# A change to a kernel

A Trainium2 kernel in raw Bass. Each change is traced through the code before it is run; then its result is given, and at the end why.

## The inputs

From the reference program:

~~~python
kernel_name = 'mk_gps_d1_gnn_r16_8e442d'
~~~

The reference program's inputs, by name, type and shape:

~~~text
x: float32 [3125, 256]
src: int32 [50000]
dst: int32 [50000]
edge_type_3: int32 [50000]
L0_gnn_conv_w: float32 [3, 3, 256, 256]
L0_gnn_gru_wih: float32 [3, 768, 256]
L0_gnn_gru_whh: float32 [3, 768, 256]
L0_gnn_gru_bih: float32 [3, 768]
L0_gnn_gru_bhh: float32 [3, 768]
L0_gnn_ln_gamma: float32 [256]
L0_gnn_ln_beta: float32 [256]
L0_mix_Wqkv: float32 [768, 256]
L0_mix_bqkv: float32 [768]
L0_mix_Wproj: float32 [256, 256]
L0_mix_bproj: float32 [256]
L0_mix_temperature: float32 [1, 8, 1, 1]
L0_ffn_Wg: float32 [256, 8]
L0_ffn_bg: float32 [8]
L0_ffn_W1: float32 [8, 256, 1024]
L0_ffn_b1: float32 [8, 1024]
L0_ffn_W2: float32 [8, 1024, 256]
L0_ffn_b2: float32 [8, 256]
~~~

## The kernel

This version passes the check below. Parts that the changes do not touch are left out, as marked.

~~~python
import concourse.bass as bass
from concourse import mybir
from contextlib import ExitStack
import math
F32 = mybir.dt.float32
F16 = mybir.dt.float16
BF16 = mybir.dt.bfloat16
I16 = mybir.dt.int16
I32 = mybir.dt.int32
ALU = mybir.AluOpType
ACT = mybir.ActivationFunctionType
AX = mybir.AxisListType
N, C, E = 3125, 256, 50000
STEPS, TYPES = 3, 3
P = 128
KC = C // P
PT = 112
TILES = 28
NP = PT * TILES
GW = 4 * PT
GROUPS = NP // GW
LAST = N - PT * (TILES - 1)
# ... lines 23 to 28 left out
EB = 4
# ... lines 30 to 41 left out
MOST = (N - 1) // DT + 1
HEADS, HD = 8, 32
ND = HD // 2 + 1
FEAT = ND * HD + HD + 1
FCH = (FEAT + P - 1) // P
FP = FCH * P
VD = HD + 1
SC = float(HD) ** 0.25
XPT, HID = 8, 1024
HC = HID // P
ST = 2 * P
# ... lines 53 to 59 stand in the diff
        count[0] += 1
        ins.then_inc(sem, 1)
        eng.wait_ge(sem, base + count[0])
        return count[0]
    return step
def scoped(nc, ctx):
    mine = []
    def sem(name):
        mine.append(nc.alloc_semaphore(name))
        return mine[-1]
# ... lines 70 to 73 left out
    return sem
def gps_layer_kernel(nc, A):
    def sb(name, shape, dt=F32):
        return nc.alloc_sbuf_tensor(name, shape, dt)
    sem = nc.alloc_semaphore
    out = A["out"]
    table0 = nc.dram_tensor("xn_rows", [NP, 2 * C], F16).ap()
    tables = [table0] + [nc.dram_tensor(f"h_rows{s}", [TYPES * NP, 2 * C], F16).ap() for s in (1, 2)]
# ... lines 82 to 89 stand in the diff
    bases = sb("bases", [1, NB], I32)
    idx0 = sb("idx0", [P, NCH], I32)
    idx1 = sb("idx1", [P, NCH], I32)
    tab = sb("tab", [1, 2], I32)
    main_at = sb("main_at", [1, NB], I32)
    shift = sb("shift", [P, 1])
    iota_keys = sb("iota_keys", [P, NKEY], F16)
    s_z = sem("const_zeroed")
    s_c = sem("const_ready")
    cdve = sem("const_dve")
    iota_d = sb("iota_d", [P, DT], I32)
    with nc.Block() as block:
        @block.gpsimd
        def _(e):
            e.memset(ident[:, :], 0.0).then_inc(s_z, 1)
            e.wait_ge(s_z, 1)
            e.affine_select(out=ident[:, :], in_=ident[:, :], compare_op=ALU.not_equal, fill=1.0,
                            base=0, pattern=[[-1, P]], channel_multiplier=1).then_inc(s_c, 1)
            e.memset(ones[:, :], 1.0).then_inc(s_c, 1)
            e.iota(iota_d[:, :], [[1, DT]], base=0, channel_multiplier=0).then_inc(s_c, 1)
        @block.vector
        def _(e):
            e.wait_ge(s_c, 3)
            for t in range(TYPES):
                e.tensor_scalar(iota_keys[:, t * DT:(t + 1) * DT], iota_d[:, :], TYPEKEY * t, None, ALU.add).then_inc(cdve, 1)
            e.wait_ge(cdve, 3)
    edge_tables(nc, A, ones, keys, bases, main_at, shift, idx0, idx1, tab)
    with nc.sbuf_tensor("acc_mix", [PT, TILES, C], F32) as acc:
        with nc.sbuf_tensor("xnT", [P, KC, NP], F32) as xnT:
# ... lines 119 to 126 stand in the diff
        def sb(name, shape, dt=F32):
            return ctx.enter_context(nc.sbuf_tensor(name, shape, dt))
        def ps(name, shape):
            return ctx.enter_context(nc.psum_tensor(name, shape, F32))
        ei = sb("ei", [P, 3, EB, P], I32)
        ef = sb("ef", [P, 3, EB, P])
        rows = sb("rows", [P, 3, EB, P])
# ... lines 134 to 139 left out
        late = sb("e_late", [1, NG])
        most = sb("e_most", [1, 5])
        most_i = sb("e_most_i", [1, 1], I32)
# ... lines 143 to 146 left out
        e_set, e_in, e_io, e_d, e_row, e_t, e_lim, e_pl, e_low, e_pb = (sem(f"edge_{n}") for n in (
            "set", "loaded", "iota", "dve", "rows", "turned", "limits", "limits_turned", "lows", "lows_spread"))
        e_flag, e_pf = sem("edge_flag"), sem("edge_flag_spread")
        with nc.Block() as block:
# ... lines 151 to 161 left out
            def _(e):
                e.memset(anti[:, :], 0.0).then_inc(e_io, 1)
                e.wait_ge(e_io, 1)
                e.affine_select(out=anti[:, :], in_=anti[:, :], compare_op=ALU.not_equal, fill=1.0,
                                base=1 - P, pattern=[[1, P]], channel_multiplier=1).then_inc(e_io, 1)
            @block.vector
            def _(e):
# ... lines 169 to 177 left out
                e.tensor_copy(rows[:, 0, :, :], ef[:, 0, :, :]).then_inc(e_row, 1)
                e.scalar_tensor_tensor(out=rows[:, 1, :, :], in0=ef[:, 2, :, :], scalar=float(NP), in1=ef[:, 0, :, :], op0=ALU.mult, op1=ALU.add).then_inc(e_row, 1)
# ... lines 180 to 182 left out
                e.tensor_scalar(rows[:, 2, :, :], ef[:, 2, :, :], -1.0, None, ALU.add).then_inc(e_row, 1)
# ... lines 184 to 194 left out
                e.tensor_copy(low3[:, :].rearrange("a (b c) -> a b c", c=BATCH), low[:, :].unsqueeze(2).to_broadcast([1, NB, BATCH])).then_inc(e_low, 1)
# ... lines 196 to 210 left out
                e.sem_inc(e_flag, 1)
# ... lines 212 to 224 left out
            def _(e):
                e.wait_ge(e_row, 3)
                e.wait_ge(e_io, 2)
                for k in range(3):
                    for b in range(EB):
                        last = e.matmul(pt[k][:, EB - 1 - b, :], rows[:, k, b, :], anti[:, :], start=True, stop=True)
                    last.then_inc(e_t, 1)
                e.wait_ge(e_lim, 2)
                for k in range(2):
                    for b in range(EB):
                        last = e.matmul(pl[k][:, (EB - 1 - b) * P:(EB - b) * P], lim[:, k, b:b + 1], anti[:, :], start=True, stop=True)
                    last.then_inc(e_pl, 1)
                e.wait_ge(e_low, 1)
                e.matmul(pb[:, :], ones[0:1, 0:P], low3[:, :], start=True, stop=True).then_inc(e_pb, 1)
                e.wait_ge(e_flag, 1)
                e.matmul(pf[:, :], ones[0:1, 0:P], most[:, 4:5], start=True, stop=True).then_inc(e_pf, 1)
def normalise(nc, tag, acc, xnT, ident, load=None, rows=None, cols=None):
    with ExitStack() as ctx:
        sem = scoped(nc, ctx)
# ... lines 244 to 248 left out
        xr = ctx.enter_context(nc.sbuf_tensor(f"{tag}_xr", [PT, 2, C], F32))
        pt = [ctx.enter_context(nc.psum_tensor(f"{tag}_pt{i}", [P, KC, 256], F32)) for i in range(2)]
        n_z, n_in, n_d, n_v, n_s, n_x, n_t, n_c, n_o, n_g, n_l, n_b = (sem(f"norm_{tag}_{n}") for n in (
            "zeroed", "loaded", "dve", "var", "std", "rows", "turned", "copied", "stored", "high", "low", "stats"))
        with nc.Block() as block:
            @block.vector
            def _(e):
                if load is not None:
                    e.memset(acc[:, TILES - 1, :], 0.0).then_inc(n_z, 1)
                    e.wait_ge(n_in, 32)
                with e.Fori(0, TILES) as i:
                    e.bn_stats(stats[:, bass.ds(i, 1), :].rearrange("p a c -> p (a c)"), acc[:, bass.ds(i, 1), :].rearrange("p a c -> p (a c)")).then_inc(n_b, 1)
# ... lines 261 to 266 left out
                e.sem_inc(n_v, 1)
                e.wait_ge(n_s, 1)
                step(e.reciprocal(rstd[:, :], std[:, :]))
                with e.Fori(0, TILES // 2) as pair:
                    i = pair * 2
                    for b in range(2):
                        e.wait_ge(n_t, i + b + 1)
                        e.tensor_scalar(xr[:, b, :], acc[:, bass.ds(i + b, 1), :].rearrange("p a c -> p (a c)"),
                                        mv[:, bass.ds(i + b, 1), 0], rstd[:, bass.ds(i + b, 1)],
                                        ALU.subtract, ALU.mult).then_inc(n_x, 1)
                        if rows is not None:
                            e.wait_ge(n_g, i + b + 1)
                            e.tensor_tensor(gm[:, bass.ds(i + b, 1), C:2 * C].rearrange("p a c -> p (a c)"), xr[:, b, :],
                                            gm[:, bass.ds(i + b, 1), 0:C].rearrange("p a c -> p (a c)"), ALU.subtract).then_inc(n_l, 1)
            @block.scalar
            def _(e):
                e.wait_ge(n_v, 1)
                e.activation(std[:, :], rstd[:, :], ACT.Sqrt).then_inc(n_s, 1)
                with e.Fori(0, TILES // 2) as pair:
                    i = pair * 2
                    for b in range(2):
                        e.wait_ge(n_x, i + b + 1)
                        if rows is not None:
                            e.activation(gm[:, bass.ds(i + b, 1), 0:C].rearrange("p a c -> p (a c)"), xr[:, b, :], ACT.Copy).then_inc(n_g, 1)
                        e.wait_ge(n_t, i + b + 3)
                        e.activation(xnT[:, :, bass.ds((i + b) * PT, PT)], pt[b][:, :, 0:PT], ACT.Copy).then_inc(n_c, 1)
            @block.tensor
            def _(e):
                e.sem_inc(n_c, 2)
                e.sem_inc(n_t, 2)
                with e.Fori(0, TILES // 2) as pair:
                    i = pair * 2
                    for b in range(2):
                        e.wait_ge(n_x, i + b + 1)
                        e.wait_ge(n_c, i + b + 1)
                        for k in range(KC):
                            last = e.transpose(pt[b][:, k, 0:PT], xr[:, b, k * P:(k + 1) * P], ident[0:PT, 0:PT])
                        last.then_inc(n_t, 1)
            @block.sync
            def _(e):
                if load is not None:
                    n = PT * (TILES - 1)
                    e.dma_start(acc[:, 0:TILES - 1, :], load[0:n, :].rearrange("(i p) c -> p i c", p=PT)).then_inc(n_in, 16)
                    e.wait_ge(n_z, 1)
                    e.dma_start(acc[0:LAST, TILES - 1, :], load[n:N, :]).then_inc(n_in, 16)
                    for i in range(0, TILES, 7):
                        e.wait_ge(n_l, i + 7)
                        e.dma_start(rows[i * PT:(i + 7) * PT, :].rearrange("(i p) c -> p i c", p=PT), gm[:, i:i + 7, :]).then_inc(n_o, 16)
# ... lines 315 to 325 left out
def mix_moments(nc, A, xnT, ident, ones, m_parts, qT):
    with ExitStack() as ctx:
        sem = scoped(nc, ctx)
        def sb(name, shape, dt=F32):
            return ctx.enter_context(nc.sbuf_tensor(f"mk_{name}", shape, dt))
        def ps(name, shape):
            return ctx.enter_context(nc.psum_tensor(f"mk_{name}", shape, F32))
# ... lines 333 to 343 left out
        part = [sb(f"part{i}", [3, 2 * C], BF16) for i in range(3)]
# ... lines 345 to 368 left out
        S = {n: sem(f"mk_{n}") for n in ("in", "zero", "mask", "set", "biased", "bq_sum", "bq", "q_sum", "q_out", "q_norm", "q_root", "q_dve", "q_spread", "q_new", "q_hi", "q_lo",
# ... lines 370 to 376 left out
        with nc.Block() as block:
# ... lines 378 to 529 left out
            def _(e):
# ... lines 531 to 533 left out
                e.sem_inc(S["set"], 1)
# ... lines 535 to 598 left out
                def features(i, h):
# ... lines 600 to 602 left out
                    W = HD + HD // 2
                    turned = bass.AP(x[0:n, :, :].tensor, x[0:n, h:h + 1, :].offset, [list(a[0]), [W, 2], [1, ND], [1, HD]])
# ... lines 605 to 645 left out
def mix_queries(nc, ident, m_parts, qT, yo):
    with ExitStack() as ctx:
        sem = scoped(nc, ctx)
        def sb(name, shape, dt=F32):
            return ctx.enter_context(nc.sbuf_tensor(f"mq_{name}", shape, dt))
        def ps(name, shape):
            return ctx.enter_context(nc.psum_tensor(f"mq_{name}", shape, F32))
# ... lines 653 to 668 left out
        py = [ps(f"py{b}", [PT, 4, 3, VD]) for b in range(2)]
        S = {n: sem(f"mq_{n}") for n in ("set", "ready", "a", "a_out", "b", "feat", "f_hi", "f_lo", "f_lo_pool", "y", "recip", "y_out")}
# ... lines 671 to 673 left out
        def rows(c):
# ... lines 675 to 819 left out
def mix_project(nc, A, acc, ident, ones, yo, acc_rows):
    with ExitStack() as ctx:
        sem = scoped(nc, ctx)
        def sb(name, shape, dt=F32):
            return ctx.enter_context(nc.sbuf_tensor(f"mp_{name}", shape, dt))
        def ps(name, shape):
            return ctx.enter_context(nc.psum_tensor(f"mp_{name}", shape, F32))
        wp = sb("wp", [P, KC, C])
        bp = sb("bp", [1, C])
        ys = [sb(f"ys{b}", [PT, C]) for b in range(2)]
# ... lines 830 to 832 left out
        S = {n: sem(f"mp_{n}") for n in ("in", "ys", "turned", "yT", "sum", "added", "parked")}
# ... lines 834 to 866 left out
                e.sem_inc(S["turned"], 2)
# ... lines 868 to 888 left out
                e.sem_inc(S["added"], 2)
# ... lines 890 to 892 left out
                    e.tensor_tensor(r, r, po[b][:, :], ALU.add).then_inc(S["added"], 1)
# ... lines 894 to 918 left out
NG = len(SIZES)
# ... lines 920 to 925 left out
def gnn(nc, A, tables, cols, idx0, idx1, keys, bases, main_at, shift, tab, iota_keys, ident, acc_rows, xf):
    with ExitStack() as ctx:
        sem = scoped(nc, ctx)
        def sb(name, shape, dt=F32):
            return ctx.enter_context(nc.sbuf_tensor(f"g_{name}", shape, dt))
        def ps(name, shape):
            return ctx.enter_context(nc.psum_tensor(f"g_{name}", shape, F32))
# ... lines 933 to 935 left out
        ring = sb("ring", [P, SLABS + 1, BATCH, 2 * C], F16)
# ... lines 937 to 947 left out
        base = sb("base", [P, KC, GW])
# ... lines 949 to 958 left out
        S = {n: sem(f"g_{n}") for n in ("w_in", "b_in", "set", "onehot", "batch", "added", "cleared", "pr", "pz", "pi", "ph", "r", "z", "t1", "t2", "n", "d",
                                        "dz", "hnew", "turn", "rows_hi", "rows_lo", "hsum", "zero", "scales", "moments", "spread", "levelled", "outer", "final", "rank", "product", "weights")}
# ... lines 961 to 968 left out
        V = [{n: sem(f"g{s}_pre_{n}") for n in ("idx", "paced", "onehot", "batch", "added", "now", "seen", "set", "done")} for s in range(STEPS)]
# ... lines 970 to 973 left out
        def last(s):
# ... lines 975 to 1050 left out
        def pe_unit(e, s, v):
            q = s * UNITS + v
            _, g, t, m = place(q)
            G, W = s * NG + g, width(g)
# ... lines 1055 to 1073 left out
        def pe_turn(e, s, v):
# ... lines 1075 to 1078 left out
            src = base_of(g) if last(s) else hn[:, t, :, :]
# ... lines 1080 to 1103 left out
        def act_unit(e, s, v):
            q = s * UNITS + v
            _, g, t, m = place(q)
            W = width(g)
# ... lines 1108 to 1119 left out
        def act_turn(e, s, v):
# ... lines 1121 to 1126 left out
            rows = rows16[n % 2]
            e.wait_ge(S["turn"], halves_before(n) + b + 1)
            e.activation(rows[:, 2 * b:2 * b + 2, 0:C], ptr[:, :, :], ACT.Copy).then_inc(S["rows_hi"], 1)
        def dve_pre(e, s):
# ... lines 1131 to 1135 left out
            idx = idx1 if s else idx0
            with e.Fori(0, rounds) as r:
                with e.Fori(0, number) as b:
                    e.tensor_copy(pre_idx[:, :], idx[:, bass.ds(b * BATCH + FIRST, BATCH)]).then_inc(V[s]["idx"], 1)
                    e.scalar_tensor_tensor(out=onehot[:, 0, :, :], in0=iota_keys[:, :].unsqueeze(1).to_broadcast([P, BATCH, NKEY]), scalar=pre_shift[:, 0:1],
                                           in1=keys[:, bass.ds(b * BATCH, BATCH)].unsqueeze(2).to_broadcast([P, BATCH, NKEY]), op0=ALU.add, op1=ALU.is_equal).then_inc(V[s]["onehot"], 1)
                    e.tensor_copy(pre_now[:, :], pre_at[0:1, bass.ds(b, 1)]).then_inc(V[s]["now"], 1)
# ... lines 1143 to 1146 left out
                    e.tensor_tensor(agg[:, :, bass.ds(o, DT)], agg[:, :, bass.ds(o, DT)], pagg[0][:, :, :], ALU.add).then_inc(V[s]["added"], 1)
# ... lines 1148 to 1157 left out
            e.tensor_tensor(agg[:, :, bass.ds(o, DT)], agg[:, :, bass.ds(o, DT)], pagg[b % BANKS][:, :, :], ALU.add).then_inc(S["added"], 1)
# ... lines 1159 to 1172 left out
        def dve_lo(e, s, v):
# ... lines 1174 to 1177 left out
            rows = rows16[n % 2]
# ... lines 1179 to 1230 left out
        def dve_reset_gate(e, s, v):
            q = s * UNITS + v
            _, g, t, m = place(q)
            W = width(g)
# ... lines 1235 to 1238 left out
            e.scalar_tensor_tensor(out=t1[:, 0:W], in0=ph[:, 0:W], scalar=bh[:, t, 4 + m:5 + m], in1=rT[:, 0:W], op0=ALU.add, op1=ALU.mult).then_inc(S["t1"], 1)
        def dve_candidate(e, s, v):
            q = s * UNITS + v
            W = width(place(q)[1])
# ... lines 1243 to 1245 left out
        def dve_difference(e, s, v):
            q = s * UNITS + v
            _, g, t, m = place(q)
            G, W = s * NG + g, width(g)
# ... lines 1250 to 1252 left out
            e.tensor_tensor(dT[:, 0:W], hT[G % 2][:, t, m, 0:W], nT[:, 0:W], ALU.subtract).then_inc(S["d"], 1)
        def dve_weigh(e, s, v):
            q = s * UNITS + v
            W = width(place(q)[1])
            e.wait_ge(S["d"], q + 1)
            e.wait_ge(S["z"], q + 1)
            e.tensor_tensor(dT[:, 0:W], dT[:, 0:W], zT[:, 0:W], ALU.mult).then_inc(S["dz"], 1)
        def dve_new(e, s, v):
            q = s * UNITS + v
            _, g, t, m = place(q)
            G, W = s * NG + g, width(g)
# ... lines 1264 to 1271 left out
            if last(s):
# ... lines 1273 to 1277 left out
                total = base_of(g)[:, m, 0:W]
                e.tensor_tensor(total, total, new, ALU.add).then_inc(S["hsum"], 1)
        with nc.Block() as block:
            @block.gpsimd
            def _(e):
                rounds, number = pre_rounds(e)
                for s in range(STEPS):
# ... lines 1285 to 1287 left out
                    with e.Fori(0, rounds) as r:
                        with e.Fori(0, number) as b:
                            e.wait_ge(V[s]["idx"], r * NB + b + 1)
                            e.sem_inc(V[s]["paced"], 1)
                            for c in range(BATCH):
                                e.indirect_dma_start(ring[:, SLABS, c, :], None, tables[s], bass.IndirectOffsetOnAxis(ap=pre_idx[:, c:c + 1], axis=0)).then_inc(pre_landed[s], 16)
                    idx = idx1 if s else idx0
                    for b in range(MB):
                        if s * MB + b >= SLABS:
                            e.wait_ge(S["batch"], s * MB + b - SLABS + 1)
                        for c in range(BATCH):
                            o = FIRST + (b + 1) * BATCH + c
                            e.indirect_dma_start(ring[:, b % SLABS, c, :], None, tables[s], bass.IndirectOffsetOnAxis(ap=idx[:, o:o + 1], axis=0)).then_inc(landed[b % SLABS], 16)
            @block.sync
            def _(e):
                def load_states(G):
# ... lines 1304 to 1309 left out
                    for t in range(TYPES):
                        src = cols[s][t] if s else cols[0]
                        if s:
                            e.wait_ge(col_store[t], 16 * ((s - 1) * NG + g + 1))
                        e.dma_start(hT[G % 2][:, t, :, 0:width(g)], src[:, :, node_at(g):node_at(g) + width(g)]).then_inc(h_in[G % 2], 16)
                def load_weights(s):
                    for t in range(TYPES):
# ... lines 1317 to 1326 left out
                        e.dma_start(wi, A["wihT"][t].rearrange("(k p) n -> p k n", p=P)).then_inc(w_type[t], 16)
                        e.dma_start(wm, A["convT"][t, s].rearrange("(k p) n -> p k n", p=P)).then_inc(w_type[t], 16)
# ... lines 1329 to 1331 left out
                e.dma_start(bi[:, :, :], A["bihT"]).then_inc(S["b_in"], 16)
                e.dma_start(bh[:, :, :], A["bhhT"]).then_inc(S["b_in"], 16)
                for t in range(TYPES):
                    e.dma_start(wh[:, t, :, :], A["whhT"][t].rearrange("(k p) n -> p k n", p=P)).then_inc(S["w_in"], 16)
                load_weights(0)
                for G in range((STEPS - 1) * NG):
# ... lines 1338 to 1340 left out
                    for t in range(TYPES):
# ... lines 1342 to 1345 left out
                        e.dma_start(tables[s + 1][a + t * NP:a + t * NP + W, :].rearrange("(a p) c -> p a c", p=PT), rows16[n % 2][:, 0:W // PT, :]).then_inc(row_store[n % 2], 16)
# ... lines 1347 to 1349 left out
                for v in range(UNITS + 6):
                    g = v // NU
                    if v == 0:
                        for i in range(2):
                            e.wait_ge(row_store[i], 16 * ROWS * s)
                        e.dma_start(scales[:, 0, :], A["L0_gnn_ln_gamma"].rearrange("(a c) -> a c", a=1).to_broadcast([PT, C])).then_inc(S["scales"], 16)
                        e.dma_start(scales[:, 1, :], A["L0_gnn_ln_beta"].rearrange("(a c) -> a c", a=1).to_broadcast([PT, C])).then_inc(S["scales"], 16)
# ... lines 1357 to 1364 left out
                    for o, (g, b, u) in enumerate(ENDS):
                        a = node_at(g) + 2 * b * PT
                        if u == v:
                            if o >= 2:
                                e.wait_ge(out_store[o % 2], 32 * (o // 2))
                            e.dma_start(parked[:, 2 * (o % 2):2 * (o % 2) + 2, :], acc_rows[a:a + 2 * PT, :].rearrange("(a p) c -> p a c", p=PT)).then_inc(parked_in[o % 2], 16)
                        if u + 5 == v:
                            e.wait_ge(S["outer"], o + 1)
                            e.dma_start(acc_rows[a:a + 2 * PT, :].rearrange("(a p) c -> p a c", p=PT), levels[:, 2 * (o % 2):2 * (o % 2) + 2, :]).then_inc(out_store[o % 2], 16)
                            e.wait_ge(S["final"], o + 1)
                            e.dma_start(xf[a:a + 2 * PT, :].rearrange("(a p) c -> p a c", p=PT), parked[:, 2 * (o % 2):2 * (o % 2) + 2, :]).then_inc(out_store[o % 2], 16)
# ... lines 1376 to 1386 left out
            def _(e):
# ... lines 1388 to 1390 left out
                e.wait_ge(S["set"], 1)
# ... lines 1392 to 1408 left out
            def _(e):
                e.memset(zero[:, :], 0.0).then_inc(S["zero"], 1)
                e.wait_ge(S["b_in"], 32)
                e.tensor_tensor(brz[:, :, :], bi[:, :, :], bh[:, :, :], ALU.add).then_inc(S["set"], 1)
                step = counted(e, S["rank"], 0)
                for s in range(STEPS):
                    dve_pre(e, s)
                    dve_batches(e, s, 0)
                    for v in range(UNITS + (6 if last(s) else 2)):
# ... lines 1418 to 1426 left out
                        if last(s):
# ... lines 1428 to 1432 left out
                        if 0 < v <= UNITS:
                            dve_new(e, s, v - 1)
                        if v < UNITS:
                            dve_reset_gate(e, s, v)
                            dve_batches(e, s, GPU * v + 5)
                            dve_batches(e, s, GPU * v + 6)
                            dve_candidate(e, s, v)
# ... lines 1440 to 1446 stand in the diff
            return ctx.enter_context(nc.sbuf_tensor(f"f_{name}", shape, dt))
        rows = sb("rows", [PT, TILES, C])
        xT = [sb(f"xT{i}", [P, KC, PT]) for i in range(2)]
        wg, bg = sb("wg", [P, KC, XPT]), sb("bg", [PT, XPT])
        none = sb("none", [P, C])
        io_i, io = sb("io_i", [PT, P], I32), sb("io", [PT, P])
        id_i, ids = sb("id_i", [PT, TILES], I32), sb("ids", [PT, TILES])
        before, column = sb("before", [PT, PT]), sb("column", [PT, 1])
        lg, at_top = sb("lg", [PT, TILES, XPT]), sb("at_top", [PT, TILES, XPT])
        top, ew = sb("top", [PT, 2, TILES]), sb("ew", [PT, TILES])
        chosen, weight = sb("chosen", [PT, 2, TILES]), sb("weight", [PT, 2, TILES])
        low, high = sb("low", [PT, TILES]), sb("high", [PT, TILES])
        side, held = sb("side", [PT, 2, TILES]), sb("held", [PT, 2, TILES])
        taken = sb("taken", [PT, TILES, XPT])
        mine = [sb(f"mine{k}", [PT, TILES, XPT]) for k in range(2)]
        run = [sb(f"run{i}", [1, TPAD + TILES, XPT]) for i in range(2)]
        full_i, full = sb("full_i", [1, XPT], I32), [sb(f"full{i}", [1, XPAD + XPT]) for i in range(2)]
        first_tile = sb("first_tile", [1, XPT + 2], I32)
# ... lines 1465 to 1500 stand in the diff
            return e.Fori(t0, t1)
        def pe_turn_slots(e):
            for k in range(KC):
                for c in range(2):
                    mm = e.transpose(px[:, k, c * P:(c + 1) * P], xg[:, c, k * P:(k + 1) * P], ident[:, :])
            mm.then_inc(S["xturned"], 1)
        def pe_gate(e, i):
            e.wait_ge(S["copied"], i + 1)
            for k in range(KC):
                mm = e.matmul(pl[:, i, :], xT[i % 2][:, k, :], wg[:, k, :], start=(k == 0), stop=(k == KC - 1))
            mm.then_inc(S["logits"], 1)
# ... lines 1512 to 1518 stand in the diff
            step(e.tensor_tensor(lg[:, :, :], pl, bg[:, :].unsqueeze(1).to_broadcast([PT, TILES, XPT]), ALU.add))
            for k in range(2):
                step(e.tensor_reduce(top[:, k, :], lg[:, :, :], AX.X, ALU.max))
                step(e.tensor_tensor(at_top[:, :, :], lg[:, :, :], top[:, k, :].unsqueeze(2).to_broadcast([PT, TILES, XPT]), ALU.is_equal))
                step(e.scalar_tensor_tensor(out=at_top[:, :, :], in0=iob, scalar=-float(XPT), in1=at_top[:, :, :], op0=ALU.add, op1=ALU.mult))
                step(e.tensor_reduce(ew[:, :], at_top[:, :, :], AX.X, ALU.min))
                step(e.tensor_scalar(chosen[:, k, :], ew[:, :], float(XPT), None, ALU.add))
                if k == 0:
                    step(e.tensor_tensor(mine[0][:, :, :], iob, chosen[:, 0, :].unsqueeze(2).to_broadcast([PT, TILES, XPT]), ALU.is_equal))
                    step(e.scalar_tensor_tensor(out=lg[:, :, :], in0=mine[0][:, :, :], scalar=-3.0e38, in1=lg[:, :, :], op0=ALU.mult, op1=ALU.add))
            e.tensor_tensor(top[:, 1, :], top[:, 1, :], top[:, 0, :], ALU.subtract).then_inc(S["gap"], 1)
            step(e.tensor_tensor(low[:, :], chosen[:, 0, :], chosen[:, 1, :], ALU.min))
            step(e.tensor_tensor(high[:, :], chosen[:, 0, :], chosen[:, 1, :], ALU.max))
            for k, c in enumerate((low, high)):
                step(e.tensor_tensor(mine[k][:, :, :], iob, c[:, :].unsqueeze(2).to_broadcast([PT, TILES, XPT]), ALU.is_equal))
            e.tensor_tensor(taken[:, :, :], mine[0][:, :, :], mine[1][:, :, :], ALU.add).then_inc(S["taken"], 1)
        def dve_weights(e, step):
            e.wait_ge(S["exp"], 1)
            step(e.tensor_scalar(top[:, 0, :], ew[:, :], 1.0, None, ALU.add))
            step(e.reciprocal(held[:, 0, :], top[:, 0, :]))
            step(e.tensor_tensor(held[:, 1, :], ew[:, :], held[:, 0, :], ALU.mult))
            step(e.tensor_tensor(side[:, 0, :], chosen[:, 0, :], chosen[:, 1, :], ALU.is_lt))
            step(e.tensor_tensor(side[:, 1, :], chosen[:, 0, :], chosen[:, 1, :], ALU.is_gt))
            for k in range(2):
                step(e.tensor_tensor(weight[:, k, :], side[:, k, :], held[:, 0, :], ALU.mult))
                step(e.tensor_tensor(top[:, k, :], side[:, 1 - k, :], held[:, 1, :], ALU.mult))
                step(e.tensor_tensor(weight[:, k, :], weight[:, k, :], top[:, k, :], ALU.add))
        def dve_place(e, step):
# ... lines 1547 to 1554 left out
            step(e.tensor_scalar(full[0][:, XPAD:], upto[:, TPAD + TILES - 1, :], 1.0, float(ST - 1), ALU.max, ALU.add))
            step(e.tensor_copy(full_i[:, :], full[0][:, XPAD:]))
            step(e.tensor_scalar(full_i[:, :], full_i[:, :], ST.bit_length() - 1, None, ALU.logical_shift_right))
            step(e.tensor_copy(full[0][:, XPAD:], full_i[:, :]))
            n = 0
            while 1 << n < XPT:
                d = 1 << n
                step(e.tensor_tensor(full[1 - n % 2][:, XPAD:], full[n % 2][:, XPAD:], full[n % 2][:, XPAD - d:XPAD + XPT - d], ALU.add))
                n += 1
            starts, spare = full[n % 2], full[1 - n % 2]
            step(e.tensor_scalar(spare[:, XPAD:], starts[:, XPAD - 1:XPAD + XPT - 1], float(ST), None, ALU.mult))
            e.tensor_tensor(offset[:, :, :], upto[:, TPAD - 1:TPAD + TILES - 1, :], spare[:, XPAD:].unsqueeze(1).to_broadcast([1, TILES, XPT]), ALU.add).then_inc(S["offsets"], 1)
            step(e.tensor_copy(first_tile[:, 0:XPT + 1], starts[:, XPAD - 1:]))
            step(e.tensor_scalar(first_tile[:, XPT + 1:XPT + 2], starts[:, XPAD + XPT - 1:], 1.0, None, ALU.add))
            e.sem_inc(S["placed"], 1)
            e.wait_ge(S["ranks"], 1)
            for k in range(2):
                step(e.tensor_tensor(mine[k][:, :, :], mine[k][:, :, :], pk.rearrange("p (t x) -> p t x", x=XPT), ALU.mult))
                step(e.tensor_reduce(posf[:, k, :], mine[k][:, :, :], AX.X, ALU.add))
            step(e.tensor_copy(pos[:, :, :], posf[:, :, :]))
            step(e.tensor_scalar(part_i[:, 0, :, :], pos[:, :, :], P - 1, None, ALU.bitwise_and))
# ... lines 1576 to 1592 stand in the diff
                def load(x):
                    e.dma_start(w1[:, x % 2, :, :], A["L0_ffn_W1"][x].rearrange("(k p) n -> p k n", p=P)).then_inc(x_in[x % 2], 16)
                    e.dma_start(w2[:, x % 2, :, :], A["L0_ffn_W2"][x].rearrange("(k p) n -> p k n", p=P)).then_inc(x_in[x % 2], 16)
                for i in range(4):
                    e.dma_start(rows[:, 7 * i:7 * i + 7, :], xf[7 * i * PT:(7 * i + 7) * PT, :].rearrange("(i p) c -> p i c", p=PT)).then_inc(rows_in[i], 16)
                    if i:
                        continue
                    e.dma_start(wg[:, :, :], A["L0_ffn_Wg"].rearrange("(k p) n -> p k n", p=P)).then_inc(S["gate_in"], 16)
                    e.dma_start(bg[:, :], A["L0_ffn_bg"].rearrange("(a n) -> a n", a=1).to_broadcast([PT, XPT])).then_inc(S["gate_in"], 16)
                e.dma_start(b1[:, :, :], A["b1T"]).then_inc(S["bias"], 16)
# ... lines 1603 to 1630 stand in the diff
                e.iota(id_i[:, :], [[PT, TILES]], base=0, channel_multiplier=1).then_inc(S["made"], 1)
                e.memset(column[:, :], 1.0).then_inc(S["made"], 1)
                e.memset(before[:, :], 1.0).then_inc(S["made"], 1)
# ... lines 1634 to 1663 stand in the diff
                e.sem_inc(S["hidden"], 4)
                e.sem_inc(S["result"], 2)
                e.sem_inc(S["expert_sum"], 2)
                e.wait_ge(S["gate_in"], 32)
                for i in range(TILES):
                    if i % 7 == 0:
                        e.wait_ge(rows_in[i // 7], 16)
                    if i >= 2:
                        e.wait_ge(S["copied"], i - 1)
                    for k in range(KC):
                        mm = e.transpose(pt[i % 2][:, k, :], rows[:, i, k * P:(k + 1) * P], ident[0:PT, 0:PT])
                    mm.then_inc(S["turned"], 1)
                    if i:
                        pe_gate(e, i - 1)
                pe_gate(e, TILES - 1)
                e.wait_ge(S["taken"], 1)
                flat = taken[:, :, :].rearrange("p t x -> p (t x)")
                e.matmul(pc, column[:, :], flat, start=True, stop=True).then_inc(S["counts"], 1)
                e.matmul(pk, before[:, :], flat, start=True, stop=False)
# ... lines 1683 to 1691 stand in the diff
                for x in range(XPT):
                    e.wait_ge(x_in[x % 2], 32 * (x // 2 + 1))
                    with expert_tiles(e, x) as t:
                        e.wait_ge(S["xcopied"], t + 1)
                        for m in range(HC):
                            e.wait_ge(S["hidden"], t * HC + m + 1)
                            for k in range(KC):
                                mm = e.matmul(p1[m % 4], w1[:, x % 2, k, m * P:(m + 1) * P], slotsT[:, k, bass.ds(t * ST, ST)], start=(k == 0), stop=(k == KC - 1))
                            mm.then_inc(S["hidden_sum"], 1)
                        e.wait_ge(fetched, t * 32 + 64)
                        pe_turn_slots(e)
                        e.wait_ge(S["hidden"], (t + 1) * HC + 4)
                        for c in range(2):
                            e.wait_ge(S["result"], t * 2 + c + 1)
# ... lines 1706 to 1712 stand in the diff
                    e.wait_ge(S["turned"], i + 1)
                    if i >= 2:
                        e.wait_ge(S["logits"], i - 1)
                    e.activation(xT[i % 2][:, :, :], pt[i % 2], ACT.Copy).then_inc(S["copied"], 1)
                e.wait_ge(S["gap"], 1)
                e.activation(ew[:, :], top[:, 1, :], ACT.Exp).then_inc(S["exp"], 1)
                e.wait_ge(S["bias"], 32)
                e.wait_ge(S["placed"], 1)
                e.wait_ge(S["xturned"], 2)
                e.activation(slotsT[:, :, 0:ST], px, ACT.Copy).then_inc(S["xcopied"], 1)
                for x in range(XPT):
                    with expert_tiles(e, x) as t:
                        for m in range(HC):
                            e.wait_ge(S["hidden_sum"], t * HC + m + 1)
                            if m == 0:
                                e.wait_ge(S["expert_sum"], t * 2 + 2)
                            e.activation(hid[:, m, :], p1[m % 4], ACT.Gelu, bias=b1[:, x, m:m + 1]).then_inc(S["hidden"], 1)
                        e.wait_ge(S["xturned"], t + 3)
                        e.activation(slotsT[:, :, bass.ds(t * ST + ST, ST)], px, ACT.Copy).then_inc(S["xcopied"], 1)
            @block.vector
            def _(e):
                step = counted(e, S["dve"], 0)
                e.memset(none[:, :], 0.0).then_inc(S["set"], 1)
                for i in range(2):
# ... lines 1737 to 1764 stand in the diff
    from concourse import mybir as _mybir
    from concourse.bass_utils import run_bass_kernel_spmd as _run
    i = {k: _np.asarray(v) for k, v in inputs.items()}
    laid = {n: i[n] for n in ("x", "src", "dst", "edge_type_3", "L0_gnn_ln_gamma", "L0_gnn_ln_beta", "L0_mix_bqkv",
                              "L0_mix_bproj", "L0_mix_temperature", "L0_ffn_Wg", "L0_ffn_bg", "L0_ffn_W1",
                              "L0_ffn_W2", "L0_ffn_b2")}
    laid["convT"] = i["L0_gnn_conv_w"].transpose(0, 1, 3, 2)
# ... lines 1772 to 1779 left out
    arrays, A = {}, {}
    for name, a in laid.items():
        a = _np.ascontiguousarray(a)
        arrays[f"in_{name}"] = a
        A[name] = nc.dram_tensor(f"in_{name}", a.shape, _mybir.dt.from_np(a.dtype), kind="ExternalInput").ap()
    A["out"] = nc.dram_tensor("out_0", (3125, 256), F32, kind="ExternalOutput").ap()
    gps_layer_kernel(nc, A)
    r = _run(nc, [arrays], core_ids=[0])
    return r.results[0]["out_0"]
~~~

## The check

Each version is built for the chip and then run in the instruction-level simulator with its race detector on. The run must end, and the outputs must be finite and agree with the reference within bounds. A version can fail by a data race, a semaphore race, a deadlock, NaN or inf, wrong values, a read of memory that it has not written, or a refusal by the build. The simulator fills memory that was never written with NaN and refuses most reads of bytes that still belong to an earlier tile.

## Change 1, to the kernel above

~~~diff
--- before.py
+++ after.py
@@ -53,7 +53,7 @@
 SLOTS = (2 * NP // ST + XPT) * ST
 HALF = TILES // 2
 TPAD, XPAD = 16, 4
-PARTS = ((0, 14), (14, 23), (23, TILES))
+SPARE = NP
 def counted(eng, sem, base):
     count = [0]
     def step(ins):
@@ -82,8 +82,7 @@
     hT0 = nc.dram_tensor("xn_cols", [P, KC, NP], F32).ap()
     hTs = [nc.dram_tensor(f"h_cols{s}", [TYPES, P, KC, NP], F32).ap() for s in (1, 2)]
     xf = nc.dram_tensor("xf_rows", [NP, C], F32).ap()
-    slots_out = nc.dram_tensor("slots_out", [SLOTS, C], F32).ap()
-    acc_rows = nc.dram_tensor("acc_rows", [NP, C], F32).ap()
+    acc_rows = nc.dram_tensor("acc_rows", [NP + P, C], F32).ap()
     ident = sb("ident", [P, P])
     ones = sb("ones", [1, 512])
     keys = sb("keys", [P, NB * BATCH])
@@ -119,8 +118,7 @@
             normalise(nc, "in", acc, xnT, ident, load=A["x"], rows=table0, cols=hT0)
             mix(nc, A, acc, xnT, ident, ones, acc_rows)
     gnn(nc, A, tables, [hT0] + hTs, idx0, idx1, keys, bases, main_at, shift, tab, iota_keys, ident, acc_rows, xf)
-    with nc.sbuf_tensor("acc", [PT, TILES, C], F32) as acc:
-        ffn(nc, A, acc, acc_rows, ident, ones, xf, slots_out, out)
+    ffn(nc, A, acc_rows, ident, ones, xf, out)
 def edge_tables(nc, A, ones, keys, bases, main_at, shift, idx0, idx1, tab):
     with ExitStack() as ctx:
         sem = scoped(nc, ctx)
@@ -1440,7 +1438,7 @@
                         if last(s):
                             dve_scale(e, v, step)
                             dve_moments(e, v, step)
-def ffn(nc, A, acc, acc_rows, ident, ones, xf, slots_out, out):
+def ffn(nc, A, acc_rows, ident, ones, xf, out):
     with ExitStack() as ctx:
         sem = scoped(nc, ctx)
         def sb(name, shape, dt=F32):
@@ -1465,36 +1463,36 @@
         offset = sb("offset", [1, TILES, XPT])
         posf, pos = sb("posf", [PT, 2, TILES]), sb("pos", [PT, 2, TILES], I32)
         part_i, part = sb("part_i", [PT, 2, 2, TILES], I32), sb("part", [PT, 2, 2, TILES])
-        idx, now = sb("idx", [P, SLOTS // P + 2], I32), sb("now", [P, 2], I32)
+        idx, now, past = sb("idx", [P, SLOTS // P + 4], I32), sb("now", [P, 2], I32), sb("past", [P, 2], I32)
+        src = sb("src", [P, SLOTS // P + 4], I32)
+        lane_i, lane_f = sb("lane_i", [P, 1], I32), sb("lane_f", [P, 1])
+        row_less = sb("row_less", [PT, 2, TILES])
+        slot_weight = sb("slot_weight", [P, SLOTS // P])
         xg = sb("xg", [P, 2, C])
         slotsT = sb("slotsT", [P, KC, SLOTS + ST])
         early = slotsT[0:PT, 0, :]
         lane = [early[:, i * HALF * P:(i + 1) * HALF * P].rearrange("p (t n) -> p t n", t=HALF) for i in range(2)]
-        tile_id = [early[:, (4 + i) * HALF * (P // 2):(5 + i) * HALF * (P // 2)].rearrange("p (t n) -> p t n", t=HALF) for i in range(2)]
+        block_of = early[:, 4 * HALF * (P // 2):5 * HALF * (P // 2)].rearrange("p (t n) -> p t n", t=HALF)
+        row_and_weight = [early[:, (5 + 2 * i) * HALF * (P // 2):(7 + 2 * i) * HALF * (P // 2)].rearrange("p (t n) -> p t n", t=HALF) for i in range(2)]
         b1, b2 = sb("b1", [P, XPT, HC]), sb("b2", [P, XPT, C])
         w1, w2 = sb("w1", [P, 2, KC, HID]), sb("w2", [P, 2, HC, C])
         hid, ys = sb("hid", [P, HC, ST]), sb("ys", [P, 2, C])
-        RING = 8
-        late = w1[0:PT, 0, :, :].rearrange("p k n -> p (k n)")
-        y = [late[:, r * C:(r + 1) * C] for r in range(RING)]
         bank = [ctx.enter_context(nc.psum_tensor(f"f_bank{i}", [P, 512], F32)) for i in range(8)]
         pt = [bank[i][:, 0:KC * PT].rearrange("p (k n) -> p k n", k=KC) for i in range(2)]
         pl = bank[2][0:PT, 0:TILES * XPT].rearrange("p (t x) -> p t x", x=XPT)
         pc, pk = bank[3][0:1, 0:TILES * XPT], bank[4][0:PT, 0:TILES * XPT]
-        pidx = bank[5][:, 0:SLOTS // P]
+        found = bank[7][:, 0:2 * (SLOTS // P)]
         p1 = [bank[i][:, 0:ST] for i in range(4)]
         p2 = [bank[4 + i][:, 0:C] for i in range(2)]
         px = bank[6][:, :].rearrange("p (k n) -> p k n", k=KC)
-        S = {n: sem(f"f_{n}") for n in ("dve", "acc_in", "turned", "copied", "logits", "set", "made", "gate_in", "zeroed",
+        S = {n: sem(f"f_{n}") for n in ("dve", "turned", "copied", "logits", "set", "made", "gate_in", "zeroed",
                                         "gap", "exp", "taken", "counts", "offsets", "ranks", "placed", "lane", "found", "idx", "bias",
-                                        "now", "xturned", "xcopied", "hidden_sum", "hidden", "expert_sum", "result", "expert_done", "weights", "used", "stored", "paced")}
+                                        "now", "xturned", "xcopied", "hidden_sum", "hidden", "expert_sum", "result", "plain", "past", "added", "stored", "paced")}
         x_in = [sem(f"f_expert_in{i}") for i in range(2)]
         rows_in = [sem(f"f_rows_in{i}") for i in range(4)]
         x_st = [sem(f"f_expert_stored{i}") for i in range(2)]
-        fetched, low_in = nc.alloc_semaphore("f_fetched"), nc.alloc_semaphore("f_low_in")
-        high_in = [nc.alloc_semaphore(f"f_high_in{r}") for r in range(RING)]
+        fetched = nc.alloc_semaphore("f_fetched")
         NFT = SLOTS // ST
-        USED = 2 * NP // ST * ST // P
         def expert_tiles(e, x):
             t0 = e.value_load(first_tile[0:1, x:x + 1], min_val=0, max_val=NFT - 1)
             t1 = e.value_load(first_tile[0:1, x + 1:x + 2], min_val=1, max_val=NFT)
@@ -1512,7 +1510,7 @@
         def dve_choose(e, step):
             e.wait_ge(S["made"], 6)
             step(e.tensor_copy(io[:, :], io_i[:, :]))
-            step(e.tensor_copy(ids[:, :], id_i[:, :]))
+            step(e.tensor_scalar(ids[:, :], id_i[:, :], -float(SPARE), None, ALU.add))
             iob = io[:, 0:XPT].unsqueeze(1).to_broadcast([PT, TILES, XPT])
             e.wait_ge(S["gate_in"], 32)
             e.wait_ge(S["logits"], TILES)
@@ -1576,17 +1574,20 @@
             step(e.tensor_scalar(part_i[:, 1, :, :], pos[:, :, :], P.bit_length() - 1, None, ALU.logical_shift_right))
             step(e.tensor_copy(part[:, :, :, :], part_i[:, :, :, :]))
         def dve_lanes(e):
+            BLOCKS = SLOTS // P
             for j in range(4):
                 k, i = j // 2, j % 2 * HALF
                 if j >= 2:
                     e.wait_ge(S["found"], j - 1)
-                b = tile_id[j % 2]
+                b = row_and_weight[j % 2]
+                e.tensor_tensor(block_of[:, :, :], io[:, 0:BLOCKS].unsqueeze(1).to_broadcast([PT, HALF, BLOCKS]),
+                                part[:, 1, k, i:i + HALF].unsqueeze(2).to_broadcast([PT, HALF, BLOCKS]), ALU.is_equal).then_inc(S["lane"], 1)
                 e.tensor_tensor(lane[j % 2], io[:, :].unsqueeze(1).to_broadcast([PT, HALF, P]),
                                 part[:, 0, k, i:i + HALF].unsqueeze(2).to_broadcast([PT, HALF, P]), ALU.is_equal).then_inc(S["lane"], 1)
-                e.tensor_tensor(b[:, :, :], io[:, 0:SLOTS // P].unsqueeze(1).to_broadcast([PT, HALF, SLOTS // P]),
-                                part[:, 1, k, i:i + HALF].unsqueeze(2).to_broadcast([PT, HALF, SLOTS // P]), ALU.is_equal).then_inc(S["lane"], 1)
-                e.wait_ge(S["lane"], 3 * j + 2)
-                e.tensor_tensor(b[:, :, :], b[:, :, :], ids[:, i:i + HALF].unsqueeze(2).to_broadcast([PT, HALF, SLOTS // P]), ALU.mult).then_inc(S["lane"], 1)
+                e.wait_ge(S["lane"], 4 * j + 2)
+                e.tensor_tensor(b[:, :, 0:BLOCKS], block_of[:, :, :], row_less[:, k, i:i + HALF].unsqueeze(2).to_broadcast([PT, HALF, BLOCKS]), ALU.mult).then_inc(S["lane"], 1)
+                e.tensor_tensor(b[:, :, BLOCKS:], block_of[:, :, :], weight[:, k, i:i + HALF].unsqueeze(2).to_broadcast([PT, HALF, BLOCKS]), ALU.mult).then_inc(S["lane"], 1)
+                e.wait_ge(S["lane"], 4 * j + 4)
         with nc.Block() as block:
             @block.sync
             def _(e):
@@ -1603,28 +1604,17 @@
                 e.dma_start(b2[:, :, :], A["L0_ffn_b2"].rearrange("(a x) c -> a x c", a=1).to_broadcast([P, XPT, C])).then_inc(S["bias"], 16)
                 load(0)
                 e.wait_ge(S["set"], 1)
-                for k in range(USED, SLOTS // P):
-                    e.dma_start(slots_out[k * P:(k + 1) * P, :], none[:, :]).then_inc(S["zeroed"], 16)
+                e.dma_start(acc_rows[SPARE:SPARE + P, :], none[:, :]).then_inc(S["zeroed"], 16)
                 load(1)
-                e.dma_start(acc[:, :, :], acc_rows.rearrange("(i p) c -> p i c", p=PT)).then_inc(S["acc_in"], 16)
-                e.wait_ge(S["zeroed"], 16 * (SLOTS // P - USED))
                 e.wait_ge(S["placed"], 1)
-                for x in range(XPT):
-                    if 1 <= x < XPT - 1:
-                        e.wait_ge(S["expert_done"], x)
-                        load(x + 1)
-                    with expert_tiles(e, x) as t:
-                        for c in range(2):
-                            e.wait_ge(S["result"], t * 2 + c + 1 + 2)
-                            e.dma_start(slots_out[bass.ds(t * ST + c * P, P), :], ys[:, c, :]).then_inc(x_st[c], 16)
-                for a, b in PARTS:
-                    e.wait_ge(S["used"], TILES + b)
-                    if b < TILES:
-                        e.dma_start(out[a * PT:b * PT, :].rearrange("(i p) c -> p i c", p=PT), acc[:, a:b, :]).then_inc(S["stored"], 16)
-                    else:
-                        e.dma_start(out[a * PT:(b - 1) * PT, :].rearrange("(i p) c -> p i c", p=PT), acc[:, a:b - 1, :]).then_inc(S["stored"], 16)
-                        e.dma_start(out[(b - 1) * PT:N, :], acc[0:LAST, b - 1, :]).then_inc(S["stored"], 16)
-                e.wait_ge(S["stored"], 16 * (len(PARTS) + 1))
+                total = e.value_load(first_tile[0:1, XPT:XPT + 1], min_val=1, max_val=NFT)
+                for x in range(1, XPT - 1):
+                    before_x = e.value_load(first_tile[0:1, x:x + 1], min_val=1, max_val=NFT)
+                    e.wait_ge(S["expert_sum"], before_x * 2 + 2)
+                    load(x + 1)
+                e.wait_ge(S["added"], total * 2 + 2)
+                e.dma_start(out[:, :], acc_rows[0:N, :]).then_inc(S["stored"], 16)
+                e.wait_ge(S["stored"], 16)
             @block.gpsimd
             def _(e):
                 e.iota(io_i[:, :], [[1, P]], base=0, channel_multiplier=0).then_inc(S["made"], 1)
@@ -1634,30 +1624,32 @@
                 e.wait_ge(S["made"], 4)
                 e.affine_select(out=before[:, :], in_=before[:, :], compare_op=ALU.is_gt, fill=0.0,
                                 base=0, pattern=[[1, PT]], channel_multiplier=-1).then_inc(S["made"], 1)
-                e.memset(idx[:, :], 0).then_inc(S["made"], 1)
+                e.iota(lane_i[:, :], [[1, 1]], base=SPARE, channel_multiplier=1).then_inc(S["made"], 1)
+                e.memset(src[:, :], 0).then_inc(S["made"], 1)
+                e.wait_ge(S["zeroed"], 16)
                 e.wait_ge(S["idx"], 1)
-                end = e.value_load(first_tile[0:1, XPT + 1:XPT + 2], min_val=2, max_val=NFT + 1)
-                last = e.value_load(first_tile[0:1, XPT - 1:XPT], min_val=1, max_val=NFT)
                 total = e.value_load(first_tile[0:1, XPT:XPT + 1], min_val=1, max_val=NFT)
-                with e.Fori(0, end) as t:
-                    e.wait_ge(S["xturned"], t + 1)
-                    e.tensor_copy(now[:, :], idx[:, bass.ds(t * 2, 2)]).then_inc(S["now"], 1)
+                def fetch(n):
+                    for c in range(2):
+                        e.indirect_dma_start(xg[:, c, :], None, xf, bass.IndirectOffsetOnAxis(ap=n[:, c:c + 1], axis=0)).then_inc(fetched, 16)
+                fetch(src[:, 0:2])
+                e.wait_ge(S["xturned"], 2)
+                e.sem_inc(S["paced"], 1)
+                fetch(src[:, 2:4])
+                with e.Fori(0, total) as t:
+                    e.wait_ge(S["xturned"], t + 3)
+                    e.tensor_copy(now[:, :], src[:, bass.ds(t * 2 + 4, 2)]).then_inc(S["now"], 1)
                     e.wait_ge(S["now"], t + 1)
                     e.sem_inc(S["paced"], 1)
+                    fetch(now)
+                    e.tensor_copy(past[:, :], idx[:, bass.ds(t * 2, 2)]).then_inc(S["past"], 1)
+                    e.wait_ge(S["past"], t + 1)
                     for c in range(2):
-                        e.indirect_dma_start(xg[:, c, :], None, xf, bass.IndirectOffsetOnAxis(ap=now[:, c:c + 1], axis=0)).then_inc(fetched, 16)
-                for c in range(2):
-                    e.wait_ge(x_st[c], last * 16 + 16)
-                e.sem_inc(S["paced"], 1)
-                for i in range(TILES):
-                    e.indirect_dma_start(rows[:, i, :], None, slots_out, bass.IndirectOffsetOnAxis(ap=pos[:, 0, i:i + 1], axis=0)).then_inc(low_in, 16)
-                for c in range(2):
-                    e.wait_ge(x_st[c], total * 16 + 16)
-                e.sem_inc(S["paced"], 1)
-                for i in range(TILES):
-                    if i >= RING:
-                        e.wait_ge(S["used"], TILES + i - RING + 1)
-                    e.indirect_dma_start(y[i % RING], None, slots_out, bass.IndirectOffsetOnAxis(ap=pos[:, 1, i:i + 1], axis=0)).then_inc(high_in[i % RING], 16)
+                        e.wait_ge(S["result"], t * 2 + c + 1 + 2)
+                        e.sem_inc(S["paced"], 1)
+                        e.indirect_dma_start(acc_rows, bass.IndirectOffsetOnAxis(ap=past[:, c:c + 1], axis=0), ys[:, c, :], None, compute_op=ALU.add).then_inc(x_st[c], 16)
+                        e.wait_ge(x_st[c], t * 16 + 16)
+                        e.sem_inc(S["added"], 1)
             @block.tensor
             def _(e):
                 e.sem_inc(S["xturned"], 1)
@@ -1683,9 +1675,9 @@
                 e.wait_ge(S["offsets"], 1)
                 e.matmul(pk, ones[0:1, 0:PT], offset[:, :, :].rearrange("p t x -> p (t x)"), start=False, stop=True).then_inc(S["ranks"], 1)
                 for j in range(4):
-                    e.wait_ge(S["lane"], 3 * j + 3)
+                    e.wait_ge(S["lane"], 4 * j + 4)
                     for i in range(HALF):
-                        mm = e.matmul(pidx, lane[j % 2][:, i, :], tile_id[j % 2][:, i, :], start=(j == 0 and i == 0), stop=(j == 3 and i == HALF - 1))
+                        mm = e.matmul(found, lane[j % 2][:, i, :], row_and_weight[j % 2][:, i, :], start=(j == 0 and i == 0), stop=(j == 3 and i == HALF - 1))
                     mm.then_inc(S["found"], 1)
                 e.wait_ge(fetched, 32)
                 pe_turn_slots(e)
@@ -1706,7 +1698,6 @@
                             for m in range(HC):
                                 mm = e.matmul(p2[c], hid[:, m, c * P:(c + 1) * P], w2[:, x % 2, m, :], start=(m == 0), stop=(m == HC - 1))
                             mm.then_inc(S["expert_sum"], 1)
-                    e.sem_inc(S["expert_done"], 1)
             @block.scalar
             def _(e):
                 for i in range(TILES):
@@ -1737,28 +1728,26 @@
                     step(e.memset(run[i][:, 0:TPAD, :], 0.0))
                     step(e.memset(full[i][:, 0:XPAD], 0.0))
                 dve_choose(e, step)
+                dve_weights(e, step)
                 dve_place(e, step)
+                step(e.tensor_tensor(row_less[:, :, :], ids[:, :].unsqueeze(1).to_broadcast([PT, 2, TILES]), part[:, 0, :, :], ALU.subtract))
                 dve_lanes(e)
                 e.wait_ge(S["found"], 4)
-                e.tensor_copy(idx[:, 0:SLOTS // P], pidx).then_inc(S["idx"], 1)
-                dve_weights(e, step)
+                e.wait_ge(S["made"], 7)
+                step(e.tensor_copy(lane_f[:, :], lane_i[:, :]))
+                step(e.tensor_scalar(idx[:, 0:SLOTS // P], found[:, 0:SLOTS // P], lane_f[:, 0:1], None, ALU.add))
+                e.tensor_scalar(src[:, 0:SLOTS // P], idx[:, 0:SLOTS // P], NP - 1, None, ALU.min).then_inc(S["idx"], 1)
+                step(e.tensor_copy(slot_weight[:, :], found[:, SLOTS // P:]))
                 e.wait_ge(S["bias"], 32)
-                for c in range(2):
-                    e.sem_inc(x_st[c], 16)
+                e.sem_inc(S["added"], 2)
                 for x in range(XPT):
                     with expert_tiles(e, x) as t:
                         for c in range(2):
                             e.wait_ge(S["expert_sum"], t * 2 + c + 1 + 2)
-                            e.wait_ge(x_st[c], t * 16 + 16)
-                            e.tensor_tensor(ys[:, c, :], p2[c], b2[:, x, :], ALU.add).then_inc(S["result"], 1)
-                e.wait_ge(S["acc_in"], 16)
-                e.wait_ge(low_in, 16 * TILES)
-                for i in range(TILES):
-                    e.scalar_tensor_tensor(out=acc[:, i, :], in0=rows[:, i, :], scalar=weight[:, 0, i:i + 1], in1=acc[:, i, :], op0=ALU.mult, op1=ALU.add).then_inc(S["used"], 1)
-                for i in range(TILES):
-                    e.wait_ge(high_in[i % RING], 16 * (i // RING + 1))
-                    e.wait_ge(S["used"], i + 1)
-                    e.scalar_tensor_tensor(out=acc[:, i, :], in0=y[i % RING], scalar=weight[:, 1, i:i + 1], in1=acc[:, i, :], op0=ALU.mult, op1=ALU.add).then_inc(S["used"], 1)
+                            e.wait_ge(S["added"], t * 2 + c + 1)
+                            e.tensor_tensor(ys[:, c, :], p2[c], b2[:, x, :], ALU.add).then_inc(S["plain"], 1)
+                            e.wait_ge(S["plain"], t * 2 + c + 1)
+                            e.tensor_tensor(ys[:, c, :], ys[:, c, :], slot_weight[:, bass.ds(t * 2 + c, 1)].to_broadcast([P, C]), ALU.mult).then_inc(S["result"], 1)
 def kernel(**inputs):
     import numpy as _np
     import concourse.bacc as _bacc
~~~

### Trace

1. Hunks in order.
- Constants: `PARTS` goes, `SPARE = NP` = 3136.
- DRAM: `slots_out` goes; `acc_rows` grows to [3264, 256].
- `ffn` loses the SBUF tensor `acc` and its arguments.
- Tiles: `idx` is [128, 68]; new are `src`, `past`, `lane_i`, `lane_f`, `row_less`, `slot_weight`. `tile_id` becomes `block_of` and `row_and_weight` inside `slotsT`. `pidx` in bank 5 becomes `found` in bank 7.
- Semaphores: "acc_in", "expert_done", "weights", "used", `low_in`, `high_in` go; "plain", "past", "added" come.
- `dve_choose`: `ids` is shifted by -3136. `dve_lanes`: four increments per trip instead of three.
- sync: one zero DMA, weight loads paced by "expert_sum", one final DRAM copy.
- gpsimd: two fetches ahead, then fetch plus accumulating scatter per tile.
- tensor: lane count 4j+4, `found`; "expert_done" increment dropped.
- vector: weights moved before placing, index and slot weights read from `found`, result scaled before the scatter.

2. Sizes. `SLOTS` = (24 + 8)·256 = 8192, so `SLOTS // P` = 64, and `early` has 8448 columns. `lane` fills 0..3584, `block_of` 3584..4480, `row_and_weight[0]` 4480..6272, `[1]` 6272..8064. Nothing overlaps and each splits as 14×64 or 14×128. SBUF shrinks by `acc` (28·1024 bytes per partition) against about 1 KiB of new small tiles.

3. Does widening `acc_rows` break another user? 3264 is not a multiple of 112, so a whole-tensor rearrange by `p=PT` would be illegal. The one in `ffn` is removed; the printed `gnn` uses slice `acc_rows[a:a + 2 * PT, :]`. The store in `mix_project` is in left-out lines, so this cannot be settled there and no fault rests on it.

4. `dve_lanes`. For j=0, `block_of` and `lane[0]` bring "lane" to 2, the wait is 4·0+2, then two products bring it to 4 and the trip waits for 4. At j=1 `block_of` may be overwritten because both readers finished. At j=2 `row_and_weight[0]` and `lane[0]` return, guarded by `e.wait_ge(S["found"], j - 1)` = 1. At j=3 the wait is found 2 and the count ends at 16. PE waits 4, 8, 12, 16. All agree.

5. The value of `found`. `row_less` = row − 3136 − lane, and `found` sums it into [lane, block]; adding `lane_f` = 3136 + lane gives the row. An empty slot gives 3136 + lane, distinct across the 128 lanes. The second 64 columns hold the weight, 0 when empty. `part[:, 0, :, :]` is [112, 2, 28], matching `row_less`, and it is the low seven bits. The matmul is 112 by 128 by 128, one bank, with `start` only on the first; no printed user besides it names `bank[7]`. `lane` is overwritten by ACT only after "xturned" 2, which PE raises after these matmuls, and the Trainium skill (TensorE page) says MATMULs complete in program order.

6. Are the weights ready early? `dve_weights` waits "exp", which ACT gives after "gap", raised in `dve_choose`; nothing from `dve_place` is needed, so no cycle forms. `weight[:, 0]` selects the lower expert's weight, matching `mine[0]` built from `low`.

7. "made": four increments, wait 4, `affine_select` 5, `iota` 6, `memset(src)` 7. The wait for 6 covers `io_i` and `id_i`; DVE's `e.wait_ge(S["made"], 7)` comes before it reads `lane_i` and writes `src`. Is unwritten `idx` read now that its memset is gone? The read is `bass.ds(t * 2, 2)` with t ≤ 31, ending at column 64, and DVE writes 0..64. `src` is read to column 2·31+6 = 68; columns 64..68 are the memset zeros. `idx` and `src` are both complete at "idx" 1, since the `idx` write is a waited `step`.

8. Fetch ring. Fetch 0 gives `fetched` 32; PE turns it, "xturned" 2 (one from its own `sem_inc`). gpsimd waits 2, fetch 1 gives 64. PE at t=0 waits 64, turns, "xturned" 3; gpsimd t=0 waits 3, fetches tile 2. At a middle t=10 it waits 13 and raises `fetched` to 416; PE at t=11 waits 11·32+64 = 416. At the last t = total−1, gpsimd waits total+2, which PE gives. One extra fetch lands unread after the last turn; it writes `xg` after its last reader, and its source rows are valid. No later tile takes those bytes in the printed code. `now` is overwritten at t+1 only after "xturned" t+4, which follows PE's wait for the fetch of trip t.

9. Scatter loop. "result" starts at 2 from PE. gpsimd t=0 waits 3 and 4; DVE gives 3 after `expert_sum` 3, `added` 1, `plain` 1. At t=1, c=0 DVE waits `added` 3: two from its own `sem_inc` and one from gpsimd after `x_st[0]` 16. So `ys[:, 0, :]` is overwritten only after its scatter landed. PE at t=1 c=0 waits "result" 3, given after the second DVE operation, so `p2[0]` is free. Does a cycle arise, since gpsimd waits results before its next fetch? PE tile t+1 needs fetch t+2, issued in gpsimd trip t before the scatter waits; DVE needs only scatter t−1 for tile t. The chain always moves forward.

10. The accumulate reads then writes its destination; the Trainium skill (DMA page) warns that a second access to the same bytes in between loses an addition, and that a repeated index in one DMA loses all but one. Each scatter is followed by `e.wait_ge(x_st[c], t * 16 + 16)` before the next is issued, so additions are serial. Within one DMA the 128 slots belong to one expert, so each row appears once, and empty slots go to distinct spare rows. Could the zeroing of rows 3136..3263 come late? gpsimd waits "zeroed" 16 before everything. Index maximum is 3263, inside 3264 rows. Accumulation and indirection are on gpsimd, the engine that supports them. `past` is rewritten only after both `x_st` waits.

11. Empty slots gather row 3135 through the `min` with 3135; that row is among those already loaded through `rows`, and its product is multiplied by 0. Bias is inside the scaling as before: (y + b2)·w.

12. sync. For x=1 it waits `expert_sum` ≥ 2·first_tile[1]+2, when expert 0's last `w2` matmul has finished; then `load(2)` into slot 0. The last, x=6, loads expert 7 into slot 1 after expert 5. `first_tile` is written before "placed". The final wait `added` = 2·total+2 is the last gpsimd increment, after the last scatter landed; the DRAM copy of 3125 rows then waits 16. The removed `x_st` preload of 16 matches the new waits starting at 16.

13. Operand legality. `tensor_scalar` from `found` has one PSUM tensor and an fp32 [P, 1] scalar. `slot_weight` column t·2+c ≤ 63 broadcasts to [128, 256]. The in-place multiply waits on "plain".

14. No printed line yields a fault. The riskiest access is the accumulating scatter to `acc_rows`, closed by the `x_st` wait per DMA and by unique rows. What remains is the left-out store into the widened `acc_rows` and builder acceptance of the accumulating scatter. The forecast is a pass.

Verdict before the run: it passes the check (chance of passing: 76 in 100).

### Result

The version passed the check. It also gave the right result on a Trainium2 chip.

## Why change 1 passed

A near version failed with a data race:

~~~text
RaceCondition: Single-core race (core 0)
READ(acc_rows) without proper synchronization with prior op WRITE(acc_rows) that updates f_expert_stored0 to 96, but this READ only waited on f_expert_stored0 >= 80 since its last clear or decrement (96 increments before that are not counted). Both are SDMA packets (numbered per (queue, engine) ring, over the whole run, in the order their producers registered them): prior is packet #1202 on SWDGE queue 0 (qPoolDynamic) engine 6; current is packet #1203 on SWDGE queue 0 (qPoolDynamic) engine 6: same ring (engine 6), but no packet from #1202 up to (not including) #1203 carries DMB, and a bit on  [cut]
[cut]
~~~

From that version to this one:

~~~diff
--- before.py
+++ after.py
@@ -1613,5 +1613,5 @@
                     e.wait_ge(S["expert_sum"], before_x * 2 + 2)
                     load(x + 1)
-                e.wait_ge(S["added"], total + 1)
+                e.wait_ge(S["added"], total * 2 + 2)
                 e.dma_start(out[:, :], acc_rows[0:N, :]).then_inc(S["stored"], 16)
                 e.wait_ge(S["stored"], 16)
@@ -1649,7 +1649,6 @@
                         e.sem_inc(S["paced"], 1)
                         e.indirect_dma_start(acc_rows, bass.IndirectOffsetOnAxis(ap=past[:, c:c + 1], axis=0), ys[:, c, :], None, compute_op=ALU.add).then_inc(x_st[c], 16)
-                    for c in range(2):
                         e.wait_ge(x_st[c], t * 16 + 16)
-                    e.sem_inc(S["added"], 1)
+                        e.sem_inc(S["added"], 1)
             @block.tensor
             def _(e):
@@ -1741,10 +1740,10 @@
                 step(e.tensor_copy(slot_weight[:, :], found[:, SLOTS // P:]))
                 e.wait_ge(S["bias"], 32)
-                e.sem_inc(S["added"], 1)
+                e.sem_inc(S["added"], 2)
                 for x in range(XPT):
                     with expert_tiles(e, x) as t:
                         for c in range(2):
                             e.wait_ge(S["expert_sum"], t * 2 + c + 1 + 2)
-                            e.wait_ge(S["added"], t + 1)
+                            e.wait_ge(S["added"], t * 2 + c + 1)
                             e.tensor_tensor(ys[:, c, :], p2[c], b2[:, x, :], ALU.add).then_inc(S["plain"], 1)
                             e.wait_ge(S["plain"], t * 2 + c + 1)
~~~

The easiest place to break was the pair of accumulating scatters into `acc_rows` within one trip. Real rows do not meet, since both blocks of a tile belong to one expert. Empty slots do: `idx` gives `SPARE` + lane in either block, so empty lane p in both blocks names the same spare row. An accumulate reads its destination and writes it later; by the DMA skill page, order on a queue or engine does not protect it, so the earlier DMA's semaphore must be waited for.

Here `e.wait_ge(x_st[c], t * 16 + 16)` stands inside the `c` loop, before the next scatter is issued. The near version issued both scatters and waited afterwards. Its message fits t=5: the c=0 scatter raises `f_expert_stored0` to 96, while the c=1 read had only waited for 80, reached at t=4. Both packets sit on the same ring, and the message says that this does not order them. The printed part of the message does not name the overlapping bytes; since real rows do not meet within a tile, they are likely spare rows. "added" now counts per block: `sem_inc` 2, waits `t * 2 + c + 1` and `total * 2 + 2`.

The trace in hindsight. The forecast was right. Step 10 decided it: each scatter's full wait comes before the next scatter, and rows are unique within one DMA. It did not say that the two DMAs of a trip can share spare rows, which is why the wait is needed.

One clause in step 10 is false: "gpsimd waits "zeroed" 16 before everything". The iotas, memsets and `affine_select` come first; the wait precedes every indirect DMA, which is enough.

The recounted numbers hold: 8448 columns, `fetched` 416 at t=10, `src` column 68, "lane" 16.

Step 3 rested on left-out lines of `mix_project`, and step 14 left open whether the builder accepts the scatter. The pass settles both.

To carry over. When a gather-back is replaced by accumulating scatters, check whether padding slots of different DMAs name the same dummy row, and that each DMA's full semaphore wait precedes the next one's issue.
